# A change to a kernel

A Trainium2 kernel in raw Bass. Each change is traced through the code before it is run; then its result is given, and at the end why.

## The inputs

From the reference program:

~~~python
kernel_name = 'mk_adaln_ffn_d1_seqx_r4_6d815f'
~~~

The reference program's inputs, by name, type and shape:

~~~text
x: float32 [64, 64, 256]
cond_512: float32 [64, 128]
L0_cond_down_project: float32 [256, 64]
L0_cond_down_gamma: float32 [128, 64]
L0_cond_down_beta: float32 [128, 64]
L0_cond_up_project: float32 [64, 256]
L0_cond_up_gamma: float32 [128, 256]
L0_cond_up_beta: float32 [128, 256]
L0_ffn_attn_norm_w: float32 [256]
L0_ffn_ffn_norm_w: float32 [256]
L0_ffn_qkv_w: float32 [256, 1536]
L0_ffn_qkv_b: float32 [1536]
L0_ffn_proj_w: float32 [1024, 256]
L0_ffn_proj_b: float32 [256]
L0_ffn_attn_sink: float32 [16]
L0_ffn_gate_w: float32 [256, 32]
L0_ffn_gate_b: float32 [32]
L0_ffn_W_up: float32 [32, 256, 512]
L0_ffn_W_down: float32 [32, 256, 256]
~~~

## The kernel

This version passes the check below. Parts that the changes do not touch are left out, as marked.

~~~python
import collections
from contextlib import ExitStack
import numpy as np
import concourse.bass as bass
from concourse import mybir
from concourse.alu_op_type import AluOpType as ALU
F32, I32, U32, BF16 = mybir.dt.float32, mybir.dt.int32, mybir.dt.uint32, mybir.dt.bfloat16
U16 = mybir.dt.uint16
F32R = mybir.dt.float32r
ACT = mybir.ActivationFunctionType
AX = mybir.AxisListType
P = 128
NSEQ, T, D = 64, 64, 256
NTOK = NSEQ * T
CH = 64
H, KV, DH = 16, 4, 64
SINK_ROWS = 3 * 2
REP = H // KV
E, TOPK, DFF = 32, 4, 256
EPS = 1e-5
KC = D // P
FC = DFF // P
MT = 512
NM = NTOK // MT
MS = MT // T
TPM = MT // P
NT = NTOK // P
NPAIR = REP + 1
LIST = NTOK + 4 * P
LT = LIST // P
# ... lines 31 to 37 stand in the diff
FRONTS, BACKS = 4, 4
IN_BUFS, MID_BUFS = 3, 3
WE = KC * 2 * DFF + FC * D
NEG = -1e30
PRODUCTS = [(0, 0), (0, 1), (1, 0)]
CHUNK_PRODUCTS = [(c, a, b) for c in range(KC) for a, b in PRODUCTS]
ORDER = [REP, 0, 1, 2, 3]
NW, NU, NPAY, NG, NY, NC = 5, 3, 3, 10, 6, 4
ROWS_AHEAD = NG - 4
# ... lines 47 to 54 stand in the diff
        cond down up sums pair pair pair pair pair value down score up
    """, """
        score route_turn turn_prob score route_turn route_turn attend sums value project turn_prob
        pair route_turn score pair route_pick attend pair value project route_count pair pair
        turn_prob value attend value down project turn_prob score attend up project
# ... lines 60 to 116 left out
ROOTS = [(m, 0, TPM) for m in range(NM - 1)] + [(NM - 1, 0, 2), (NM - 1, 2, 3), (NM - 1, 3, 4)]
# ... lines 118 to 141 left out
    own = set(start + period + end)
# ... lines 143 to 154 left out
class Once:
    def __init__(self, engine):
        self.engine, self.passed = engine, {}
    def wait_ge(self, sem, value):
        if value > self.passed.get(sem.name, 0):
            self.engine.wait_ge(sem, value)
            self.passed[sem.name] = value
class Own:
    def __init__(self, sem):
        self.sem, self.count = sem, 0
    def mark(self, instruction):
        instruction.then_inc(self.sem, 1)
        self.count += 1
        return self.count
def by_seq(ap):
    return ap.rearrange("p (b s) -> p b s", s=T)
def program(nc, d):
    ctx = ExitStack()
    part1 = ExitStack()
    def sb(name, shape, dt=F32, stack=ctx):
        return stack.enter_context(nc.sbuf_tensor(name, shape, dt))
    def sem(name):
        return ctx.enter_context(nc.semaphore(name))
    lists = nc.dram_tensor("lists", (E * LIST + P, ROW), F32, kind="Internal").ap()
# ... lines 179 to 183 left out
    ident = sb("ident", [P, P])
# ... lines 185 to 222 left out
    ring_space = ring[:, :].bitcast(F32)
# ... lines 224 to 248 left out
    gexp = sb1("gexp", [P, TPM, TOPK])
    gsum = sb1("gsum", [P, 2, TPM])
    onehot = sb1("onehot", [P, TPM * TOPK, E])
    picked = sb1("picked", [P, TPM, E], BF16)
    rank = sb1("rank", [P, TPM, E])
    slot_f = sb1("slot_f", [P, TPM * TOPK])
    slot_i = [sb1(f"slot_i{i}", [P, TPM * TOPK], I32) for i in range(NPAY)]
    entry = [sb1(f"entry{i}", [P, TPM * TOPK, 4]) for i in range(NPAY)]
    q_space, rot_space = q_r[0][:, :, :, :].rearrange("p g a n -> p (g a n)"), rot[1][:, :, :].rearrange("p o n -> p (o n)")
    SIZE = TOPK * ROW
    put_rows = [sb1(f"put_rows{i}", [P, TOPK, ROW]) for i in range(NPUT)] + [
# ... lines 260 to 262 left out
    g_up, g_down, cond_t = start[:, 0:2 * D], start[:, 2 * D:2 * D + P], start[:, 640:640 + NSEQ]
# ... lines 264 to 266 left out
    whole_up = start_w[:, qk_size + v_size:qk_size + v_size + D]
# ... lines 268 to 270 left out
    chunks = [(whole, parts, slice(c * (size // KC), (c + 1) * (size // KC)))
              for whole, parts, size in ((whole_qk, parts_qk, qk_size), (whole_v, parts_v, v_size))
# ... lines 273 to 277 left out
    tiles_i = plan_space[:, 3 * E:4 * E].bitcast(I32)
# ... lines 279 to 282 left out
    first = sb("picks0", [P, NP, TOPK, D])
    pair_i = sb("pair_i", [P, NET], I32)
    twice = sb("twice", [P, NET])
    plan_list = sb("plan_list", [1, 2 * P], I32)
    plan_f = sb("plan_f", [1, 2 * P])
    plan_e = sb("plan_e", [1, 2 * P], I32)
# ... lines 289 to 295 stand in the diff
    mid = [sb(f"mid{i}", [P, DFF]) for i in range(MID_BUFS)]
# ... lines 297 to 303 stand in the diff
    front = [scores[:, 0, :], scores[:, 1, :], gbank[0][:, :], gbank[1][:, :]]
    back = [gbank[2][:, :], scores[:, 2, :], scores[:, 3, :], gbank[3][:, :]]
    plan_row = gbank[2][0:1, 0:2 * P]
    list_row = gbank[3][0:1, 0:2 * P]
    overlap_rows = scores[:, 2, 0:2 * P]
    s_vector = sem("s_vector")
    s_early, s_middle, s_late, s_fill, s_before = (sem(f"s_{n}") for n in ("early", "middle", "late", "fill", "before"))
    s_packed, s_tagged, s_plan_list = (sem(f"s_{n}") for n in ("packed", "tagged", "plan_list"))
    s_x_t = sem("s_x_t")
    s_rot = [sem(f"s_rot{i}") for i in range(3)]
    s_x2_row = [sem(f"s_x2_row{i}") for i in range(2 * TPM)]
    s_x_rows = [sem(f"s_x_rows{i}") for i in range(NC)]
    s_whole, s_lower_out = ([sem(f"{n}{i}") for i in range(NW)] for n in ("s_whole", "s_lower_out"))
    s_upper_out = [sem(f"s_upper_out{i}") for i in range(NU)]
    s_listed = [sem(f"s_listed{i}") for i in range(NPUT + NLATE)]
    s_rows_in = [sem(f"s_rows_in{i}") for i in range(NG)]
    s_put = [sem(f"s_put{i}") for i in range(NY)]
    s_weight = [sem(f"s_weight{i}") for i in range(RING)]
    s_wready, s_used, s_back, s_resid, s_out = (sem(f"s_{n}") for n in ("wready", "used", "back", "resid", "out"))
    s_picks = [sem(f"s_picks{i}") for i in range(NPICK)]
    (s_cond, s_down, s_up, s_ssq1, s_qk, s_v, s_scores, s_pt, s_pv, s_proj, s_x2_turn, s_gate,
     s_count) = (sem(f"s_{n}") for n in (
         "cond", "down", "up", "ssq1", "qk", "v", "scores", "pt", "pv", "proj", "x2_turn", "gate",
         "count"))
    s_plan_row, s_in_turn, s_ug, s_mid_turn = (
        sem(f"s_{n}") for n in ("plan_row", "in_turn", "ug", "mid_turn"))
    (s_c_in, s_d_mul, s_d_sum, s_u_mul, s_u_add, s_x0, s_scaled, s_w_split, s_consts_b, s_normed, s_h, s_q_mul,
     s_v_s, s_shift, s_norm, s_x2, s_glog, s_gsub, s_picked, s_filled, s_slot_i) = (
         sem(f"s_{n}") for n in (
             "c_in", "d_mul", "d_sum", "u_mul", "u_add", "x0", "scaled", "w_split", "consts_b", "normed", "h",
             "q_mul", "v_s", "shift", "norm", "x2", "glog", "gsub", "picked", "filled",
# ... lines 335 to 341 stand in the diff
         "act", "sq", "w_upper", "log1", "rms1", "h_upper", "exp", "sinkexp", "prob_t", "y", "ssq2", "log2", "rms2", "x2_t", "gexp",
         "upper"))
    s_in_upper, s_silu, s_rows_out = (sem(f"s_{n}") for n in ("in_upper", "silu", "rows_out"))
    s_memset, s_u_sum, s_q_add, s_lower = (sem(f"s_{n}") for n in ("memset", "u_sum", "q_add", "lower"))
    ONES = 1
    early = [
        (cond_t[:, :], d["cond_t"]), (g_down[:, 0:CH], d["g_down"]), (g_down[:, CH:P], d["b_down"]),
        (g_up[:, 0:D], d["g_up"]), (g_up[:, D:2 * D], d["b_up"]),
# ... lines 350 to 352 left out
    middle = [
# ... lines 354 to 357 left out
        (b_v[:, :], d["b_v"]), (ident[:, :], d["ident"]),
# ... lines 359 to 367 left out
    ]
    EARLY, MIDDLE, LATE = 16 * len(early), 16 * len(middle), 16 * len(late)
    FILL, BEFORE = 16 * (AHEAD + 1), 16 * E
    LAST = NT - 1
    put_at = [t % NPUT if t < NT - 2 * TPM else (NPUT + k if k < NLATE else (k - NLATE if k < NLATE + NPUT else k - NLATE))
# ... lines 373 to 378 stand in the diff
        w = Once(e)
        def load_x_t(m):
            if m:
                w.wait_ge(s_x0, KC * m)
                w.wait_ge(s_down, m)
# ... lines 384 to 397 left out
        def store_third(q):
            n, k = divmod(q, 3)
            at = slice(k * THIRD, (k + 1) * THIRD)
# ... lines 401 to 432 left out
        for name, k in steps_of("SP"):
# ... lines 434 to 449 left out
        def load_expert(n):
            r = n % RING
            e.dma_start(ring[:, r * 2 * WE:(r + 1) * 2 * WE].bitcast(F32).rearrange("p (h n) -> p h n", h=2),
                        w_parts[n].rearrange("h p n -> p h n")).then_inc(s_weight[r], 16)
        def say_ready(n):
            w.wait_ge(s_weight[n % RING], 16 * (n // RING + 1))
            e.sem_inc(s_wready, 1)
# ... lines 457 to 463 left out
        w.wait_ge(s_proj, NT)
        for n in range(1, RING):
            load_expert(n)
        for n in range(1, RING):
            say_ready(n)
# ... lines 469 to 474 stand in the diff
            used = e.value_load(ring_wait[0:1, n - RING:n - RING + 1], min_val=1, max_val=NET + 1)
# ... lines 476 to 496 stand in the diff
        e.memset(ones[:, :], 1.0)
        e.memset(ones_b[:, :], 1.0)
        e.memset(mask[:, :, :, :], 0.0)
        for i in range(2):
            e.memset(beside[i][:, :, :, :], 0.0)
        for i in range(NPAY):
            e.memset(entry[i][:, :, :], 0.0)
        for i in range(NPUT):
            e.memset(put_rows[i][:, :, D:ROW], 0.0)
        e.memset(eps[:, :], EPS).then_inc(s_memset, 1)
        def up(m):
            for c in range(KC):
# ... lines 509 to 511 left out
                e.tensor_tensor(t_mul[:, :], t_mul[:, :], t_add[:, :], ALU.add).then_inc(s_u_sum, 1)
# ... lines 513 to 515 left out
            for c in range(KC):
                w.wait_ge(s_u_sum, KC * m + c + 1)
                e.tensor_tensor(x0_t[m % 2][:, c, :], tmp[1][2 * c][:, :], x_t[:, c, :], ALU.add).then_inc(s_x0, 1)
        def pair(m, nth):
# ... lines 520 to 534 left out
            e.tensor_tensor(out[1], by_seq(t[2][:, :]), by_seq(t[3][:, :]), ALU.add).then_inc(s_q_add, 1)
        def put(n):
            t, k = divmod(n, TOPK)
# ... lines 538 to 542 left out
            e.indirect_dma_start(
                out=lists, out_offset=bass.IndirectOffsetOnAxis(ap=slot_i[r % NPAY][:, s * TOPK + k:s * TOPK + k + 1], axis=0),
# ... lines 545 to 558 left out
        def scatter(i):
            w.wait_ge(s_rows_out, i + 1)
            e.indirect_dma_start(
                out=pick_rows, out_offset=bass.IndirectOffsetOnAxis(ap=pair_i[:, i:i + 1], axis=0),
                in_=rows_out[i % NY][:, :], in_offset=None, bounds_check=PAIRS - 1, oob_is_err=False).then_inc(
# ... lines 564 to 569 stand in the diff
        def take(b):
            if freed[b]:
                w.wait_ge(*freed[b])
            return gbank[b]
        def cond(banks):
# ... lines 575 to 629 left out
        def score(t):
# ... lines 631 to 635 left out
            half = [slice(go * DH, (go + 1) * DH) for go in range(2)]
# ... lines 637 to 711 left out
        def route_count(r, banks):
            _, lo, hi = ROOTS[r]
# ... lines 714 to 752 left out
        w.wait_ge(s_x2, NT)
        w.wait_ge(s_x2_t, NT)
# ... lines 755 to 766 left out
        e.sem_inc(s_used, 1)
        w.wait_ge(s_late, LATE)
        _, at = nc.values_load_multi_w_load_instructions(
# ... lines 770 to 783 left out
        def load_slots(k):
            _, slots[k] = nc.values_load_multi_w_load_instructions(
                plan_slot[0:1, k * BATCH:(k + 1) * BATCH], engines=[mybir.EngineType.PE], min_val=0,
                max_val=(RING - 1) * 2 * WE,
                skip_runtime_bounds_check_because="the plan holds ring offsets and expert numbers")
        def load_readies(k):
            _, readies[k] = nc.values_load_multi_w_load_instructions(
                plan_wait[0:1, k * BATCH:(k + 1) * BATCH], engines=[mybir.EngineType.PE], min_val=1, max_val=E,
# ... lines 792 to 804 left out
        def turn_mid(i):
            bank = back[i % BACKS]
            w.wait_ge(s_mid, i + 1)
            for c in range(FC):
                ins = e.transpose(bank[:, c * P:(c + 1) * P], mid[i % MID_BUFS][:, c * P:(c + 1) * P], ident[:, :])
            ins.then_inc(s_mid_turn, 1)
        def expert_down(i):
            out, at = back[i % BACKS][:, D:2 * D], slot_of[i][0]
            w.wait_ge(s_mid_parts, i + 1)
            for k, (c, x, y) in enumerate(CHUNK_PRODUCTS):
                if k == 1 and i + 2 >= BACKS:
                    w.wait_ge(s_rows_out, i + 2 - BACKS + 1)
                ins = e.matmul(out, mid_parts[i % 2][x][:, c, :],
                               ring[:, bass.ds(at + y * WE + KC * 2 * DFF + c * D, D)],
                               start=k == 0, stop=k == len(CHUNK_PRODUCTS) - 1)
            ins.then_inc(s_used, 1)
        w.wait_ge(s_norm, NT)
        w.wait_ge(s_v_s, NT)
# ... lines 823 to 827 left out
        for i in range(NET + 3):
            if i == 5:
                w.wait_ge(s_plan_list, 1)
            if 2 <= i < NET + 2:
                turn_mid(i - 2)
            if i < NET:
                ready = slot(i)[1]
                if 0 < i < NET - 2:
# ... lines 836 to 840 left out
                    turn_in(2)
            if i % BATCH == BATCH - 3 and i + 3 < NET:
                load_slots(i // BATCH + 1)
            if i % BATCH == BATCH - 2 and i + 2 < NET:
                load_readies(i // BATCH + 1)
# ... lines 846 to 861 stand in the diff
        for dst, src in early[0::2]:
            e.dma_start(dst, src).then_inc(s_early, 16)
        for dst, src in middle[0::2]:
            e.dma_start(dst, src).then_inc(s_middle, 16)
        def cond():
            w.wait_ge(s_early, EARLY)
            e.activation(w_up[:, 0, :], whole_up, ACT.Copy).then_inc(s_up_upper, 1)
# ... lines 869 to 878 left out
        def weights():
            for n, (whole, parts, at) in enumerate(chunks):
                w.wait_ge(s_scaled, n + 1)
                e.activation(parts[:, 0, at], whole[:, at], ACT.Copy).then_inc(s_w_upper, 1)
        def root2(r):
            m, lo, hi = ROOTS[r]
            w.wait_ge(s_ssq2, TPM * m + hi)
            e.activation(ssq[m % 2][:, lo:hi], ssq[m % 2][:, lo:hi], ACT.Ln, bias=eps[:, 0:1], scale=1.0 / D).then_inc(
# ... lines 887 to 891 left out
        def norm1_sums(m, banks):
            bank = gbank[banks[0]]
            w.wait_ge(s_ssq1, m + 1)
            w.wait_ge(s_memset, ONES)
            e.activation(bank[:, :], bank[:, :], ACT.Ln, bias=eps[:, 0:1], scale=1.0 / D).then_inc(s_log1, 1)
            w.wait_ge(s_log1, m + 1)
            e.activation(bank[:, :], bank[:, :], ACT.Exp, scale=-0.5).then_inc(s_rms1, 1)
        def norm1_apply(m):
            for c in range(KC):
# ... lines 901 to 903 left out
                e.activation(h_t[m % 2][:, 0, c, :], tmp[0][c][:, :], ACT.Copy).then_inc(s_h_upper, 1)
# ... lines 905 to 909 left out
        def turn_prob(t, banks):
            for hb in range(2):
# ... lines 912 to 914 left out
                e.activation(prob_t[:, 2 * hb:2 * hb + 2, :], gbank[banks[hb]][:, :].rearrange("p (g n) -> p g n", g=2),
                             ACT.Copy).then_inc(s_prob_t, 1)
        def attend(t, banks):
# ... lines 918 to 920 left out
            for b in range(2):
                e.activation(y_t[:, :, :, b, :].rearrange("p g j s -> p (g j) s"),
                             gbank[banks[b]][:, :].rearrange("p (c s) -> p c s", s=T), ACT.Copy).then_inc(s_y, 1)
# ... lines 924 to 931 left out
        def route_turn(t, banks):
# ... lines 933 to 936 left out
            e.activation(x2_t[:, :, at], gbank[banks[0]][:, 0:D].rearrange("p (c n) -> p c n", c=KC), ACT.Copy).then_inc(
# ... lines 938 to 942 left out
        def put_rows_free(t):
            if put_at[t] in put_at[:t]:
                w.wait_ge(*listed(max(u for u in range(t) if put_at[u] == put_at[t])))
            elif put_at[t] >= NPUT:
                w.wait_ge(s_scores, NT - TPM)
# ... lines 948 to 951 left out
        def pack(t):
# ... lines 953 to 955 left out
            e.activation(put_rows[put_at[t]][:, :, 0:D], x2[m % 2][:, s, :].unsqueeze(1).to_broadcast([P, TOPK, D]),
                         ACT.Copy).then_inc(s_packed, 1)
        def tag(t):
# ... lines 959 to 961 left out
            e.activation(put_rows[put_at[t]][:, :, D:D + 4], entry[r % NPAY][:, s * TOPK:(s + 1) * TOPK, :],
                         ACT.Copy).then_inc(s_tagged, 1)
        def split(q):
# ... lines 965 to 968 left out
            e.activation(w_upper[q % NU], w_third[q % NW].bitcast(F32), ACT.Copy).then_inc(s_upper, 1)
# ... lines 970 to 1003 left out
        def load_x_rows(c):
            if c == 0:
                w.wait_ge(s_back, 16)
            if c >= NC:
                w.wait_ge(s_resid, c - NC + 1)
            e.dma_start(x_rows[c % NC], d["x"][c * NX * P:(c + 1) * NX * P, :].rearrange("(t p) n -> p t n", p=P)).then_inc(
                s_x_rows[c % NC], 16)
        def turn_in(i):
            w.wait_ge(s_in_turn, i + 1)
            for c in range(KC):
                if c == 1 and i - 5 >= NY:
                    w.wait_ge(s_put[(i - 5) % NY], 16 * ((i - 5) // NY))
# ... lines 1016 to 1018 left out
        def expert_up(i):
            w.wait_ge(s_ug, i + 1)
            e.activation(silu[i % 2][:, :], front[i % FRONTS][:, DFF:2 * DFF], ACT.Silu,
                         scale=rows_in[i % NG][:, D + 2:D + 3]).then_inc(s_silu, 1)
        def expert_down(i):
            if i >= NY:
                w.wait_ge(s_put[i % NY], 16 * (i // NY))
            w.wait_ge(s_used, i + 2)
            e.activation(rows_out[i % NY][:, :], back[i % BACKS][:, D:2 * D], ACT.Copy,
                         scale=rows_in[i % NG][:, D + 1:D + 2]).then_inc(s_rows_out, 1)
        row_at = {}
        def load_row_at(k):
            _, row_at[k] = nc.values_load_multi_w_load_instructions(
                plan_list[0:1, k * BATCH:(k + 1) * BATCH], engines=[mybir.EngineType.Activation], min_val=0,
                max_val=E * LIST * ROW, skip_runtime_bounds_check_because="the plan holds places of list tiles")
        def load_rows(i):
            if i >= NG:
                w.wait_ge(s_rows_out, i - NG + 1)
            if i < AHEAD:
                rows = lists[i * LIST + P:i * LIST + 2 * P, :]
            else:
                rows = lists_flat[bass.ds(row_at[i // BATCH][i % BATCH], P * ROW)].rearrange("(p w) -> p w", w=ROW)
            e.dma_start(rows_in[i % NG][:, :], rows).then_inc(s_rows_in[i % NG], 16)
        for t in sorted(max(u for u in range(NT) if put_at[u] == b) for b in range(NPUT + NLATE)):
            w.wait_ge(*listed(t))
        for i in range(AHEAD):
# ... lines 1045 to 1048 left out
        for i in range(AHEAD, ROWS_AHEAD):
# ... lines 1050 to 1052 left out
        for i in range(NET + 3):
            if 0 < i < NET - 2:
                turn_in(i + 2)
            if i < NET:
                expert_up(i)
            if i == 0:
                turn_in(2)
            if i >= 3:
                expert_down(i - 3)
            if (i + ROWS_AHEAD) % BATCH == 0 and i + ROWS_AHEAD < NET:
                load_row_at((i + ROWS_AHEAD) // BATCH)
            if i + ROWS_AHEAD < NET:
# ... lines 1065 to 1079 stand in the diff
            bank = gbank[banks[0]]
            w.wait_ge(s_cond, 1)
            e.tensor_copy(c_down[:, :], bank[:, 0:NSEQ]).then_inc(s_c_in, 1)
            e.tensor_copy(c_up[:, :, :], bank[:, NSEQ:5 * NSEQ].rearrange("p (c n) -> p c n", c=4)).then_inc(s_c_in, 1)
            w.wait_ge(s_memset, ONES)
# ... lines 1085 to 1087 left out
        def down(m, banks):
            bank = gbank[banks[0]]
            _, d_add, d_sum, _ = tmp[0]
            seqs = slice(m * MS, (m + 1) * MS)
# ... lines 1092 to 1095 left out
            e.tensor_tensor(by_seq(bank[0:CH, :]), by_seq(bank[0:CH, :]),
                            c_down[0:CH, seqs].unsqueeze(2).to_broadcast([CH, MS, T]), ALU.mult)
            e.tensor_tensor(by_seq(d_add[0:CH, :]), by_seq(bank[CH:P, :]),
                            c_down[CH:P, seqs].unsqueeze(2).to_broadcast([CH, MS, T]), ALU.mult).then_inc(s_d_mul, 1)
            w.wait_ge(s_d_mul, m + 1)
            e.tensor_tensor(d_sum[0:CH, :], bank[0:CH, :], d_add[0:CH, :], ALU.add).then_inc(s_d_sum, 1)
# ... lines 1102 to 1109 left out
        def up(m, banks):
            seqs = slice(m * MS, (m + 1) * MS)
# ... lines 1112 to 1114 left out
            for c in range(KC):
                t_mul, t_add = tmp[1][2 * c], tmp[1][2 * c + 1]
                w.wait_ge(s_up, (KC + 1) * m + c + 1)
                e.tensor_tensor(by_seq(t_mul[:, :]), by_seq(gbank[banks[c]][:, :]),
                                c_up[:, c, seqs].unsqueeze(2).to_broadcast([P, MS, T]), ALU.mult).then_inc(s_u_mul, 1)
                w.wait_ge(s_up, (KC + 1) * (m + 1))
                e.tensor_tensor(by_seq(t_add[:, :]), by_seq(gbank[banks[KC]][:, :]),
                                c_up[:, KC + c, seqs].unsqueeze(2).to_broadcast([P, MS, T]), ALU.mult).then_inc(s_u_add, 1)
        def weights():
            w.wait_ge(s_middle, MIDDLE)
            for n, (whole, parts, at) in enumerate(chunks):
                e.tensor_scalar(whole[:, at], whole[:, at], norm1_w[:, n % KC:n % KC + 1], None, ALU.mult).then_inc(s_scaled, 1)
            for n, (whole, parts, at) in enumerate(chunks):
                w.wait_ge(s_w_upper, n + 1)
                e.tensor_tensor(parts[:, 1, at], whole[:, at], parts[:, 0, at].bitcast(F32), ALU.subtract).then_inc(
                    s_w_split, 1)
        def constants():
# ... lines 1132 to 1150 left out
            for k in range(2):
                w.wait_ge(s_vector, got)
                got = own.mark(e.scalar_tensor_tensor(out=sink_left[at, 2, :], in0=sink_b[at, k, :], scalar=sink_part[at, k:k + 1],
# ... lines 1154 to 1157 left out
        def norm1_apply(m, banks):
            w.wait_ge(s_rms1, m + 1)
            for c in range(KC):
                e.tensor_tensor(tmp[0][c][:, :], x0_t[m % 2][:, c, :], gbank[banks[0]][:, :], ALU.mult).then_inc(s_normed, 1)
# ... lines 1162 to 1166 left out
        def pair(m, nth, banks):
# ... lines 1168 to 1173 left out
            for n, o, sine in ((0, 0, 0), (2, 0, 1), (1, 1, 1), (3, 1, 0)):
                w.wait_ge(s_qk, 2 * (NPAIR * m + nth) + o + 1)
                e.scalar_tensor_tensor(
                    out=by_seq(t[n][:, :]), in0=by_seq(gbank[banks[o]][:, :]), scalar=b_qk[:, 2 * j + o:2 * j + o + 1],
                    in1=rope[:, trig + sine:trig + sine + 1, :].to_broadcast([P, MS, T]), op0=ALU.add,
                    op1=ALU.mult).then_inc(s_q_mul, 1)
        def value(t, banks):
# ... lines 1181 to 1183 left out
            e.tensor_tensor(v_s[t % 2][:, :], gbank[banks[0]][:, 0:KV * DH], b_v[:, :], ALU.add).then_inc(s_v_s, 1)
# ... lines 1185 to 1194 left out
        def softmax_b(t):
# ... lines 1196 to 1208 left out
            e.tensor_tensor(pr[:, :, :], score_view(t), st[:, 4, :].unsqueeze(2).to_broadcast([P, 16, T]),
                            ALU.mult).then_inc(s_norm, 1)
        def project(t, banks):
# ... lines 1212 to 1217 left out
            e.tensor_tensor(x2[m % 2][:, s, :], gbank[banks[0]][:, 0:D], b_o[:, :], ALU.add).then_inc(s_x2, 1)
        def route_pick(r, banks):
# ... lines 1220 to 1245 left out
            with nc.allow_low_precision("sums of 0 and 1"):
                e.tensor_reduce(picked[:, 0:n, :], onehot[:, 0:n * TOPK, :].rearrange("p (s k) n -> p s n k", k=TOPK),
                                axis=AX.X, op=ALU.add).then_inc(s_picked, 1)
        ranked = {}
        def route_count(r, banks):
# ... lines 1251 to 1258 left out
            e.tensor_tensor(filled[:, :], filled[:, :], bank[:, n * E:(n + 1) * E], ALU.add).then_inc(s_filled, 1)
# ... lines 1260 to 1319 left out
        got = own.mark(e.tensor_tensor(tiles_f[0][:, :], filled[:, :], list_base[:, :], ALU.subtract))
# ... lines 1321 to 1327 left out
        got = own.mark(e.scalar_tensor_tensor(out=tiles_i[:, :], in0=expert_no[:, :], scalar=1.0, in1=tiles_i[:, :],
# ... lines 1329 to 1334 left out
        while 1 << steps_up < E:
# ... lines 1336 to 1339 left out
            got = own.mark(e.tensor_tensor(b[:, by:E], a[:, by:E], a[:, 0:E - by], ALU.add))
            steps_up += 1
        ends, ends_done = tiles_f[steps_up % 2], got
        w.wait_ge(s_vector, ends_done)
        got = own.mark(e.tensor_tensor(
            ended[:, :, :], ends[:, :].unsqueeze(1).to_broadcast([P, 2, E]),
# ... lines 1346 to 1348 left out
        products = own.mark(e.tensor_tensor(
            ended_n[:, :, :], ended[:, :, :], tiles_n[:, :].unsqueeze(1).to_broadcast([P, 2, E]), ALU.mult))
        steps_to = own.mark(e.tensor_tensor(
            ended_to[:, :, :], ended[:, :, :], step_to[:, :].unsqueeze(1).to_broadcast([P, 2, E]), ALU.mult))
        of_expert = own.mark(e.tensor_reduce(of_tile[:, 0, :], ended[:, :, :], axis=AX.X, op=ALU.add))
        w.wait_ge(s_vector, products)
        got = own.mark(e.tensor_reduce(of_tile[:, 1, :], ended_n[:, :, :], axis=AX.X, op=ALU.add))
        w.wait_ge(s_vector, steps_to)
        last_row = own.mark(e.tensor_reduce(of_tile[:, 4, :], ended_to[:, :, :], axis=AX.X, op=ALU.add))
        w.wait_ge(s_vector, got)
        got = own.mark(e.tensor_tensor(of_tile[:, 1, :], tile_no[:, 0:2], of_tile[:, 1, :], ALU.subtract))
        w.wait_ge(s_vector, last_row)
        last_row = own.mark(e.tensor_scalar(of_tile[:, 4, :], of_tile[:, 4, :], filled[:, 0:1], float(-P), ALU.add, ALU.add))
        w.wait_ge(s_vector, got)
        got = own.mark(e.scalar_tensor_tensor(out=of_tile[:, 2, :], in0=of_tile[:, 0, :], scalar=float(LT),
                                              in1=of_tile[:, 1, :], op0=ALU.mult, op1=ALU.add))
        w.wait_ge(s_vector, got)
        got = own.mark(e.tensor_scalar(of_tile[:, 2, :], of_tile[:, 2, :], float(P), float(2 * P), ALU.mult, ALU.add))
# ... lines 1367 to 1371 left out
        e.tensor_scalar(of_tile[:, 3, :], of_tile[:, 0, :], float(E - 1), None, ALU.min).then_inc(s_expert, 1)
        assert RING == 4
# ... lines 1374 to 1377 left out
        w.wait_ge(s_vector, got)
        got = own.mark(e.tensor_scalar(plan_f[:, :], plan_e[:, :], -float(RING), None, ALU.mult))
        w.wait_ge(s_vector, got)
        got = own.mark(e.tensor_tensor(plan_f[:, :], plan_f[:, :], plan_row, ALU.add))
        w.wait_ge(s_vector, got)
# ... lines 1383 to 1389 stand in the diff
        masked = own.mark(e.tensor_scalar(twice[:, AHEAD:NET], overlap_rows[:, AHEAD:NET], tile_no[:, 2:3], float(PAIRS),
                                          ALU.is_gt, ALU.mult))
        w.wait_ge(s_vector, masked)
        def turn_in(i):
            w.wait_ge(s_in_upper, i + 1)
            e.tensor_tensor(pair_i[:, i:i + 1], rows_in[i % NG][:, D:D + 1], twice[:, i:i + 1], ALU.add)
            for c in range(KC):
                ins = e.scalar_tensor_tensor(
                    out=in_parts[i % IN_BUFS][1][:, c, :], in0=front[i % FRONTS][:, c * P:(c + 1) * P],
                    scalar=norm2_w[:, c:c + 1], in1=in_parts[i % IN_BUFS][0][:, c, :].bitcast(F32), op0=ALU.mult,
                    op1=ALU.subtract)
            ins.then_inc(s_in_lower, 1)
        def expert_mid(i):
            w.wait_ge(s_silu, i + 1)
            e.scalar_tensor_tensor(out=mid[i % MID_BUFS][:, :], in0=front[i % FRONTS][:, 0:DFF],
                                   scalar=rows_in[i % NG][:, D + 2:D + 3],
                                   in1=silu[i % 2][:, :], op0=ALU.mult, op1=ALU.mult).then_inc(s_mid, 1)
        def turn_mid(i):
            upper, lower = mid_parts[i % 2]
            turned = back[i % BACKS][:, 0:D].rearrange("p (c n) -> p c n", c=FC)
            w.wait_ge(s_mid_turn, i + 1)
# ... lines 1411 to 1416 stand in the diff
            e.tensor_tensor(resid[:, c * NX:(c + 1) * NX, :], resid[:, c * NX:(c + 1) * NX, :], x_rows[c % NC],
                            ALU.add).then_inc(s_resid, 1)
        turn_in(0)
        turn_in(1)
        for i in range(NET + 2):
            if i >= 2:
                turn_mid(i - 2)
            if 0 < i < NET - 2:
                turn_in(i + 2)
            if i < NET:
                expert_mid(i)
            if i == 0:
# ... lines 1429 to 1444 stand in the diff
        @block.sync
        def _(e):
            sync_program(e)
        @block.scalar
        def _(e):
            scalar_program(e)
        @block.vector
        def _(e):
            vector_program(e)
        @block.gpsimd
        def _(e):
            gpsimd_program(e)
        @block.tensor
        def _(e):
            tensor_program(e)
def _constants():
    f = np.float32
    p = np.arange(P)
    pos = np.arange(T, dtype=f) / f(32.0)
    inv = (f(1.0) / np.power(f(150000.0), np.arange(0, DH, 2, dtype=f) / f(DH))).astype(f)
    angle = (pos[:, None] * inv[None, :]).astype(f)
    cos, sin = np.cos(angle).T[p % 32], np.sin(angle).T[p % 32]
    scale = f(DH ** -0.5)
    unused = np.zeros((P, ROW), f)
    unused[:, D] = PAIRS + p
    mask_rows = np.zeros((P, P), f)
    mask_rows[0:T] = np.tile(np.eye(T, dtype=f), (1, 2))
    mask_rows[T:T + SINK_ROWS] = np.tile(np.repeat(np.eye(2, dtype=f), T, axis=1), (3, 1))
    return {
        "rope": np.stack([cos * scale, sin * scale, cos, sin], 1).astype(f),
        "causal": np.where(np.arange(T)[None, :] > np.arange(T)[:, None], f(NEG), f(0)).astype(f),
        "mask_rows": mask_rows,
        "sink_part": np.repeat(np.eye(3, dtype=f), 2, axis=0),
        "ident": np.eye(P, dtype=f),
        "earlier": (p[:, None] < p[None, :]).astype(f),
        "expert_no": np.tile(np.arange(E, dtype=f), (P, 1)),
        "list_base": np.tile(np.arange(E, dtype=f) * LIST + P, (P, 1)),
        "pair_no": (TOPK * (P * np.arange(TPM)[None, :, None] + p[:, None, None])
                    + np.arange(TOPK)[None, None, :]).reshape(P, TPM * TOPK).astype(f),
        "list_begin": np.tile(np.arange(E, dtype=f) * LIST + P + P * (np.arange(E) < AHEAD), (P, 1)).astype(f),
# ... lines 1485 to 1490 stand in the diff
    from concourse.bass_utils import run_bass_kernel_spmd
    a = {n: np.asarray(v) for n, v in inputs.items()}
    wide = lambda v: np.ascontiguousarray(np.broadcast_to(v, (P, v.shape[-1])))
    cols = []
    for j in range(NPAIR):
        for o in range(2):
            for g in range(KV):
                head = (REP * g + j) * DH if j < REP else H * DH + g * DH
                cols += list(head + 2 * np.arange(DH // 2) + o)
    cols = np.array(cols)
    qkv_w, qkv_b = a["L0_ffn_qkv_w"], a["L0_ffn_qkv_b"]
    rows = np.concatenate([(REP * (2 * gp + go) + j) * DH + np.arange(DH)
                           for gp in range(2) for j in range(REP) for go in range(2)])
    heads = np.array([[REP * (2 * gp + go) + 2 * pa + q for go in range(2) for gp in range(2) for pa in range(2)
                       for _ in range(2)] for q in range(2)])
    arrays = {
        "x": a["x"].reshape(NTOK, D),
# ... lines 1508 to 1511 left out
        "w_down": a["L0_cond_down_project"], "w_up": np.concatenate([a["L0_cond_up_project"]] * 2),
# ... lines 1513 to 1516 left out
        "w_o": a["L0_ffn_proj_w"][rows], "b_o": wide(a["L0_ffn_proj_b"]),
        "sink": a["L0_ffn_attn_sink"][np.tile(heads, (3, 1))],
# ... lines 1519 to 1524 left out
    for name, v in arrays.items():
        v = np.ascontiguousarray(v)
        sent["in_" + name] = v
        d[name] = nc.dram_tensor("in_" + name, v.shape, mybir.dt.from_np(v.dtype), kind="ExternalInput").ap()
    d["out"] = nc.dram_tensor("out_0", (NTOK, D), F32, kind="ExternalOutput").ap()
# ... lines 1530 to 1532 left out
~~~

## The check

Each version is built for the chip and then run in the instruction-level simulator with its race detector on. The run must end, and the outputs must be finite and agree with the reference within bounds. A version can fail by a data race, a semaphore race, a deadlock, NaN or inf, wrong values, a read of memory that it has not written, or a refusal by the build. The simulator fills memory that was never written with NaN and refuses most reads of bytes that still belong to an earlier tile. The race detector takes semaphore waits and drains, with what follows from them, as order. Queue order serves between TensorE's matmuls and transposes, except in the row-tile case below; on another engine it does not order a compute instruction's write after an earlier compute instruction's read, whatever the distance. It also counts as data races, when nothing orders them, two engines on one PSUM bank and 32-partition quadrant, reads included; two matmuls from different row tiles of one tiling mode into one bank and quadrant; and two Pool instructions in which different Q7 cores both read or both write the same 16 partitions, the cores being counted from each operand's start partition. A wait on an engine's compute instruction covers its earlier compute instructions. Most reads of SBUF or PSUM bytes last written under another tensor's name are refused, padding included.

## Change 1, to the kernel above

~~~diff
--- before.py
+++ after.py
@@ -31,7 +31,7 @@
 LINE = 16
 ROW = D + LINE
 PAIRS = NTOK * TOPK
-AHEAD = 1
+AHEAD = 3
 NET = PAIRS // P + E - 1 + (AHEAD - 1)
 NET2 = 4 * -(-(NET - P) // 4)
 RING = 4
@@ -47,8 +47,10 @@
 NPUT, NLATE = 2, 4
 NP = 4
 PARTS = NT // NP
-NPICK = 5
+NPICK = 7
+SUMS = [(3, 1, 0), (3, 1, 0), (1, 2, 1), (2, 1, 1), (2, 1, 1), (1, 2, 1), (2, 1, 1), (3, 1, 0)]
 BATCH = 8
+PUTS = -(-NET // NY)
 NX, XSTEP = 4, 12
 ORDERS = {
     "PE": ("""
@@ -289,7 +291,10 @@
     plan_slot = sb("plan_slot", [1, 2 * P], I32)
     plan_wait = sb("plan_wait", [1, 2 * P], U16)
     ring_wait = sb("ring_wait", [1, E], I32)
-    all_out = sb("all_out", [1, 1], I32)
+    put_no = sb("put_no", [1, NY, PUTS])
+    put_tiles = sb("put_tiles", [1, NY, PUTS])
+    put_count = sb("put_count", [1, NY])
+    put_wait = sb("put_wait", [1, NY], I32)
     rows_in = [sb(f"rows_in{i}", [P, ROW]) for i in range(NG)]
     in_parts = [[sb(f"in_part{i}{h}", [P, KC, P], F32R) for h in range(2)] for i in range(IN_BUFS)]
     silu = [sb(f"silu{i}", [P, DFF]) for i in range(2)]
@@ -297,7 +302,10 @@
     mid_parts = [[sb(f"mid_part{i}{h}", [P, FC, P], F32R) for h in range(2)] for i in range(2)]
     resid = sb("resid", [P, NT, D])
     rows_out = [sb(f"rows_out{i}", [P, D]) for i in range(NY)]
-    picks = [first] + [sb(f"picks{i}", [P, NP, TOPK, D]) for i in range(1, NPICK)]
+    picks = [first] + [sb(f"picks{i}", [P, NP, TOPK, D]) for i in range(1, NPICK - 2)]
+    picks += [ring_space[:, i * NP * TOPK * D:(i + 1) * NP * TOPK * D].rearrange("p (t k n) -> p t k n", t=NP, k=TOPK)
+              for i in range(2)]
+    assert 2 * NP * TOPK * D <= (E - 1) % RING * 2 * WE
     x_rows = [picks[1][:, c, :, :] for c in range(NC)]
     gbank = [ctx.enter_context(nc.psum_tensor(f"gbank{i}", [P, 512], F32)) for i in range(GBANKS)]
     scores = ctx.enter_context(nc.psum_tensor("scores", [P, 4, 512], F32))
@@ -335,7 +343,9 @@
              "slot_i"))
     (s_expert, s_ring_wait, s_plan, s_in_lower, s_mid, s_mid_parts, s_final) = (
         sem(f"s_{n}") for n in ("expert", "ring_wait", "plan", "in_lower", "mid", "mid_parts", "final"))
-    s_sum, s_summed = sem("s_sum"), sem("s_summed")
+    s_sum, s_summed, s_tile_sum, s_put_no, s_put_wait = (
+        sem(f"s_{n}") for n in ("sum", "summed", "tile_sum", "put_no", "put_wait"))
+    s_third_half, s_third_whole, s_third_sum = (sem(f"s_third_{n}") for n in ("half", "whole", "sum"))
     s_act_upper, s_up_upper, s_up_split = sem("s_act_upper"), sem("s_up_upper"), sem("s_up_split")
     (s_act, s_sq, s_w_upper, s_log1, s_rms1, s_h_upper, s_exp, s_sinkexp, s_prob_t, s_y, s_ssq2, s_log2, s_rms2, s_x2_t, s_gexp,
      s_upper) = (sem(f"s_{n}") for n in (
@@ -373,6 +383,8 @@
               for t in range(NT) for k in [t - (NT - 2 * TPM)]]
     def listed(t):
         return s_listed[put_at[t]], 16 * TOPK * put_at[:t + 1].count(put_at[t])
+    by_tensor = [(c, n + k) for c, (n, by_pe, _) in enumerate(SUMS) for k in range(by_pe)]
+    thirds = [sum(by_pool for _, _, by_pool in SUMS[:c + 1]) for c in range(PARTS)]
     def score_view(t):
         return scores[:, 2 * (t % 2):2 * (t % 2) + 2, :].rearrange("p h (c k) -> p (h c) k", k=T)
     def sync_program(e):
@@ -469,6 +481,7 @@
         w.wait_ge(s_ug, 1)
         for k in range(2 * TPM):
             w.wait_ge(s_x2_row[(LAST - k) % (2 * TPM)], 16 * ((LAST - k) // (2 * TPM) + 1))
+        e.dma_start(put_no[:, :, :], d["put_no"]).then_inc(s_put_no, 16)
         e.dma_start(resid[:, :, :], x2_rows.rearrange("(t p) n -> p t n", p=P)).then_inc(s_back, 16)
         w.wait_ge(s_ring_wait, 1)
         for n in range(RING, E):
@@ -476,21 +489,30 @@
             e.wait_ge(s_used, used)
             load_expert(n)
             say_ready(n)
+        w.wait_ge(s_put_wait, 1)
+        _, puts = nc.values_load_multi_w_load_instructions(
+            put_wait[0:1, 0:NY], engines=[mybir.EngineType.SP], min_val=16, max_val=16 * PUTS)
         w.wait_ge(s_resid, NT // NX)
-        rows = e.value_load(all_out[0:1, 0:1], min_val=NY + 1, max_val=NET + NY)
-        e.wait_ge(s_rows_out, rows)
+        for k in range(NY):
+            e.wait_ge(s_put[k], puts[k])
         for c in range(PARTS):
             if c >= NPICK:
                 w.wait_ge(s_final, c - NPICK + 1)
                 w.wait_ge(s_sum, c - NPICK + 1)
+                w.wait_ge(s_third_sum, thirds[c - NPICK])
             e.dma_start(picks[c % NPICK][:, :, :, :],
                         pick_rows[c * NP * P * TOPK:(c + 1) * NP * P * TOPK, :].rearrange("(t p k) n -> p t k n", p=P, k=TOPK)
                         ).then_inc(s_picks[c % NPICK], 16)
         for c in range(PARTS):
+            n = SUMS[c][0]
             w.wait_ge(s_final, c + 1)
-            e.dma_start(d["out"][c * NP * P:(c * NP + NP - 1) * P, :].rearrange("(t p) n -> p t n", p=P),
-                        resid[:, c * NP:c * NP + NP - 1, :]).then_inc(s_out, 16)
-        w.wait_ge(s_out, 16 * 2 * PARTS)
+            e.dma_start(d["out"][c * NP * P:(c * NP + n) * P, :].rearrange("(t p) n -> p t n", p=P),
+                        resid[:, c * NP:c * NP + n, :]).then_inc(s_out, 16)
+            if SUMS[c][2]:
+                t = c * NP + NP - 1
+                w.wait_ge(s_third_sum, thirds[c])
+                e.dma_start(d["out"][t * P:(t + 1) * P, :], resid[:, t, :]).then_inc(s_out, 16)
+        w.wait_ge(s_out, 16 * sum(1 + by_pe + by_pool for _, by_pe, by_pool in SUMS))
     def gpsimd_program(e):
         w = Once(e)
         e.memset(w_down_ones[:, :, CH:P], 1.0)
@@ -564,6 +586,19 @@
                     s_put[i % NY], 16)
         for i in range(NET):
             scatter(i)
+        for c in range(PARTS):
+            if SUMS[c][2]:
+                pk, t = picks[c % NPICK], NP - 1
+                w.wait_ge(s_picks[c % NPICK], 16 * (c // NPICK + 1))
+                w.wait_ge(s_resid, NT // NX)
+                e.tensor_tensor(pk[:, t, 0:2, :], pk[:, t, 0:2, :], pk[:, t, 2:4, :], ALU.add).then_inc(s_third_half, 1)
+                w.wait_ge(s_third_half, thirds[c])
+                e.tensor_tensor(pk[:, t, 0, :], pk[:, t, 0, :], pk[:, t, 1, :], ALU.add).then_inc(s_third_whole, 1)
+                w.wait_ge(s_third_whole, thirds[c])
+                e.tensor_tensor(resid[:, c * NP + t, :], resid[:, c * NP + t, :], pk[:, t, 0, :], ALU.add).then_inc(
+                    s_third_sum, 1)
+        for k in range(NY):
+            w.wait_ge(s_put[(NET - 1 - k) % NY], 16 * ((NET - 1 - k) // NY + 1))
     def tensor_program(e):
         w = Once(e)
         freed = [None] * GBANKS
@@ -846,16 +881,18 @@
             if i >= 3:
                 expert_down(i - 3)
         w.wait_ge(s_mid, NET)
-        for c in range(PARTS):
-            bank, t = gbank[c % 2][:, 0:D], c * NP + NP - 1
-            if c >= 2:
-                w.wait_ge(s_summed, c - 1)
+        for n, (c, t) in enumerate(by_tensor):
+            bank = gbank[n % 2][:, 0:D]
+            if n >= 2:
+                w.wait_ge(s_summed, n - 1)
             w.wait_ge(s_resid, NT // NX)
-            e.matmul(bank, ident[:, :], resid[:, t, :], start=True, stop=False)
+            e.matmul(bank, ident[:, :], resid[:, c * NP + t, :], start=True, stop=False)
             w.wait_ge(s_picks[c % NPICK], 16 * (c // NPICK + 1))
             for k in range(TOPK):
-                ins = e.matmul(bank, ident[:, :], picks[c % NPICK][:, NP - 1, k, :], start=False, stop=k == TOPK - 1)
-            ins.then_inc(s_sum, 1)
+                ins = e.matmul(bank, ident[:, :], picks[c % NPICK][:, t, k, :], start=False, stop=k == TOPK - 1)
+            ins.then_inc(s_tile_sum, 1)
+            if n + 1 == len(by_tensor) or by_tensor[n + 1][0] != c:
+                e.sem_inc(s_sum, 1)
     def scalar_program(e):
         w = Once(e)
         e.preload_act_table_set("natural_log_exp_and_others")
@@ -1065,15 +1102,11 @@
                 load_rows(i + ROWS_AHEAD)
             if i % XSTEP == 0 and 2 <= i // XSTEP < 2 + NT // NX:
                 load_x_rows(i // XSTEP - 2)
-        for k in range(NY):
-            w.wait_ge(s_put[(NET - 1 - k) % NY], 16 * ((NET - 1 - k) // NY + 1))
-        e.sem_inc(s_rows_out, NY)
-        for c in range(PARTS):
-            t = c * NP + NP - 1
-            w.wait_ge(s_sum, c + 1)
-            e.activation(resid[:, t, :], gbank[c % 2][:, 0:D], ACT.Copy).then_inc(s_summed, 1)
-            w.wait_ge(s_summed, c + 1)
-            e.dma_start(d["out"][t * P:(t + 1) * P, :], resid[:, t, :]).then_inc(s_out, 16)
+        for n, (c, t) in enumerate(by_tensor):
+            w.wait_ge(s_tile_sum, n + 1)
+            e.activation(resid[:, c * NP + t, :], gbank[n % 2][:, 0:D], ACT.Copy).then_inc(s_summed, 1)
+            w.wait_ge(s_summed, n + 1)
+            e.dma_start(d["out"][(c * NP + t) * P:(c * NP + t + 1) * P, :], resid[:, c * NP + t, :]).then_inc(s_out, 16)
     def vector_program(e):
         w, own = Once(e), Own(s_vector)
         def cond(banks):
@@ -1383,7 +1416,6 @@
         e.tensor_scalar(plan_slot[:, :], plan_f[:, :], float(2 * WE), None, ALU.mult).then_inc(s_plan, 1)
         e.tensor_scalar(plan_wait[:, :], plan_row, 1.0, None, ALU.add).then_inc(s_plan, 1)
         e.tensor_scalar(plan_list[:, :], list_row, float(ROW), None, ALU.mult).then_inc(s_plan_list, 1)
-        e.tensor_scalar(all_out[:, :], ends[0:1, E - 1:E], float(AHEAD + NY), None, ALU.add)
         e.tensor_scalar(ring_wait[:, :], ends[0:1, :], float(AHEAD + 1), None, ALU.add).then_inc(s_ring_wait, 1)
         w.wait_ge(s_plan_row, 2)
         e.memset(twice[:, 0:AHEAD], 0.0)
@@ -1411,6 +1443,14 @@
             got = own.mark(e.tensor_copy(upper[:, :, :], turned))
             w.wait_ge(s_vector, got)
             e.tensor_tensor(lower[:, :, :], turned, upper[:, :, :].bitcast(F32), ALU.subtract).then_inc(s_mid_parts, 1)
+        def put_waits():
+            w.wait_ge(s_put_no, 16)
+            below = own.mark(e.tensor_scalar(put_tiles[:, :, :], put_no[:, :, :], ends[0:1, E - 1:E], 16.0, ALU.is_lt,
+                                             ALU.mult))
+            w.wait_ge(s_vector, below)
+            below = own.mark(e.tensor_reduce(put_count[:, :], put_tiles[:, :, :], axis=AX.X, op=ALU.add))
+            w.wait_ge(s_vector, below)
+            e.tensor_copy(put_wait[:, :], put_count[:, :]).then_inc(s_put_wait, 1)
         def residual(c):
             w.wait_ge(s_back, 16)
             w.wait_ge(s_x_rows[c % NC], 16 * (c // NC + 1))
@@ -1429,16 +1469,19 @@
                 turn_in(2)
             if i % XSTEP == 0 and 3 <= i // XSTEP < 3 + NT // NX:
                 residual(i // XSTEP - 3)
+            if i == XSTEP:
+                put_waits()
         for c in range(PARTS):
             pk = picks[c % NPICK]
             w.wait_ge(s_picks[c % NPICK], 16 * (c // NPICK + 1))
-            at = slice(c * NP, c * NP + NP - 1)
-            half = own.mark(e.tensor_tensor(pk[:, 0:NP - 1, 0:2, :], pk[:, 0:NP - 1, 0:2, :], pk[:, 0:NP - 1, 2:4, :], ALU.add))
+            n = SUMS[c][0]
+            at = slice(c * NP, c * NP + n)
+            half = own.mark(e.tensor_tensor(pk[:, 0:n, 0:2, :], pk[:, 0:n, 0:2, :], pk[:, 0:n, 2:4, :], ALU.add))
             w.wait_ge(s_vector, half)
-            whole = own.mark(e.tensor_tensor(pk[:, 0:NP - 1, 0, :], pk[:, 0:NP - 1, 0, :], pk[:, 0:NP - 1, 1, :], ALU.add))
+            whole = own.mark(e.tensor_tensor(pk[:, 0:n, 0, :], pk[:, 0:n, 0, :], pk[:, 0:n, 1, :], ALU.add))
             w.wait_ge(s_back, 16)
             w.wait_ge(s_vector, whole)
-            e.tensor_tensor(resid[:, at, :], resid[:, at, :], pk[:, 0:NP - 1, 0, :], ALU.add).then_inc(s_final, 1)
+            e.tensor_tensor(resid[:, at, :], resid[:, at, :], pk[:, 0:n, 0, :], ALU.add).then_inc(s_final, 1)
     banks_for = banks_of()
     with ctx:
         block = ctx.enter_context(nc.Block())
@@ -1485,6 +1528,7 @@
         "tile_no": np.concatenate([np.maximum(np.stack([p, p + P], 1) - AHEAD, 0), p[:, None]], 1).astype(f),
         "begun_slot": (2 * WE * np.arange(AHEAD, dtype=np.int32))[None, :],
         "fill_rows": unused,
+        "put_no": (np.arange(NY)[:, None] + NY * np.arange(PUTS)[None, :] - AHEAD)[None].astype(f),
     }
 def kernel(**inputs):
     import concourse.bacc as bacc
~~~

### Trace

1. Hunks in order.
 - `AHEAD` 1→3 alters `NET`, `NET2`, `FILL`, the begun rows and `tile_no`.
 - `NPICK` becomes 7; `SUMS` and `PUTS` are new.
 - `all_out` gives way to `put_no`, `put_tiles`, `put_count`, `put_wait`.
 - `picks[5]` and `picks[6]` become views of `ring_space`.
 - Semaphores `s_tile_sum`, `s_put_no`, `s_put_wait` and three `s_third_*` are added; `by_tensor` and `thirds` are new.
 - SP loads `put_no`, waits on `s_put[k]` with register values, and stores in new shares.
 - Pool sums tile 3 of some parts and takes the final `s_put` waits.
 - PE sums over `by_tensor`, with `s_tile_sum` on the matmul and a `sem_inc` of `s_sum`.
 - ACT loses its final six `s_put` waits and the `sem_inc(s_rows_out, NY)`.
 - DVE gains `put_waits` at i=12 and sums n tiles a part. `put_no` joins the constants.

2. Sizes. `PAIRS`=16384, so `NET`=128+31+2=161, `NET2`=4*ceil(33/4)=36, `PUTS`=ceil(161/6)=27. Batches reach column 168, within the 256 columns of `plan_slot`. The rows in `put_no` have shape (1,6,27), equal to the tensor.

3. Does AHEAD=3 break the plan? `tile_no`, `list_begin`, `begun_slot`, `twice[:, 0:AHEAD]` and `ring_wait` all follow `AHEAD`. Expert 0 ends with tile index `ends[0]+2`. `s_used` begins at 1 and gains one per tile, so it then holds `ends[0]+4`, which is the `float(AHEAD + 1)` wait. Expert 4 is therefore loaded only after expert 0's last read. The line with `in0=expert_no[:, :], scalar=1.0` has its operators left out. A minimum of one tile for each expert after 0 would account for the `(AHEAD - 1)` in `NET`, but that line is not decided by the print. The offset of `of_tile[:, 2]` is also partly left out. The begun tiles read `lists[i * LIST + P:...]` for i=0,1,2 and experts 1 to 3 are loaded after `s_proj`, so slots 0 to 2 exist.

4. Does the new put wait count the right tiles? Entry (k,j) is k+6j-3, compared with `ends[0:1, E - 1:E]` by `is_lt`, so a tile counts when k+6j < total+3. With total 140 there are 143 real tiles: k=0 counts j=0..23, giving 24*16=384; k=5 counts i=5..137 by 6, giving 23*16=368. Those are the counts `scatter` reaches. The next scatter of one k needs `s_rows_out`, and ACT's `expert_down(i)` waits for the former `s_put`, so two increments never compete for one value. The bounds 16 and 432 hold.

5. Who wrote `ends` when it is read at i=12? The old `all_out` read stood among the planning lines; the new one is later. `tiles_f` is defined in lines left out, near `plan_space`. Tensors freed with `part1` could be covered by `resid`, whose load follows `s_ug`. The allocation order puts `first = sb("picks0"...` straight after the planning views, and `picks0` is written only after `w.wait_ge(s_put_wait, 1)`. That suggests the bytes survive, but the defining lines are missing, so this is a residual risk.

6. Operands in `put_waits`: fp32 input, a [1,1] fp32 pointer scalar, immediate 16.0; a reduce to fp32; a copy to int32. Each step waits on `s_vector` for its predecessor. `put_no` arrives by DMA and is waited with `s_put_no` 16. SP issues it after `s_ug`, before the expert loop; DVE needs it at i=12. PE's first trip precedes both, so no cycle forms.

7. Ring aliasing. `WE`=1024+512=1536, a slot is 3072 words. Two parts take 8192 words, in slots 0 to 2, which end at 9216. Do padding tiles still read there? After the real tiles the expert is `min(E-1)`=31, slot 3, words 9216 to 12287. Experts 28 to 30 are finished because SP waited `s_put` for every real tile, which leads through `s_rows_out` and `s_used` to the PE. The earlier ring loads were waited in `say_ready`. The overlay is disjoint from every later read.

8. Shares. `SUMS` rows total 4 each. `by_tensor` has 10 entries; part 2 gives PE tiles 1 and 2, DVE tile 0, Pool tile 3. `thirds`=[0,0,1,2,3,4,5,5]. Pool's three adds are separated by waits on `s_third_half` and `s_third_whole` with 1 at part 2 and 5 at part 6. All operands are SBUF, start at partition 0 and lie in tile 3, disjoint from the others. `s_resid` 8 matches 32/4 chunks. SP stores after `s_third_sum` reaches `thirds[c]`.

9. PE banks: n=0 uses gbank 0, n=1 gbank 1, n=2 waits `s_summed` 1, n=9 waits 8. ACT waits `s_tile_sum` n+1. `s_mid` NET, waited before the loop, covers the DVE reads of `front`, and ACT's Silu through `s_silu`. Part 5's two tiles are n=6 and 7, in different banks.

10. Reload of `picks[0]` for c=7: SP waits `s_final` 1, `s_sum` 1 and `thirds[0]`=0. Is `s_sum` a completion of the matmuls that read `picks[0]`? It now comes from `e.sem_inc(s_sum, 1)` behind `ins.then_inc(s_tile_sum, 1)`. The Trainium skill's page "PSUM — Partial Sum Buffer" warns that a sequencer-only increment can fire before the earlier matmul completes. On hardware that is a thin guarantee. The check, however, states that a wait on an engine's compute instruction covers its earlier compute instructions, and `sem_inc` is an instruction in PE's stream. Under that rule the read is ordered before the DMA; whether the detector treats this increment so is the weak point.

11. `s_out`: SP issues 8 + 5, ACT 10, in all 23, and the wait is 16*sum(1+by_pe+by_pool) = 16*(8+10+5). It agrees. Pool's final loop takes over the six `s_put` waits removed from ACT, and nothing else used the extra `NY` on `s_rows_out`, since `all_out` has gone with its wait.

12. Space: the `put_*` tensors add about 1.4 KB a partition and the two added pick buffers none. The full total cannot be formed.

13. Weighing. No printed line gives a certain fault. The riskiest access is the c=7 DMA into `picks[0]`, closed by `w.wait_ge(s_sum, c - NPICK + 1)` under the check's rule on earlier instructions; next come the late read of `ends` and the unseen AHEAD lines. The forecast is a pass, with a data race at the `sem_inc` as the main alternative.

Verdict before the run: it passes the check (chance of passing: 66 in 100).

### Result

The version failed with a data race.

~~~text
RaceCondition: Single-core race (core 0)
WRITE(picks0) without proper synchronization with prior op READ(picks0) which is PE instruction #5487, but this WRITE is only synchronized with PE instructions through #5473. The current op is SDMA packets on HWDGE queue of SP (qSPDynamicHW) engines 0,1,2,3,4,5,6,7,8,9,10,11,12,13,14,15 (#491 on engine 0).
Prior Instruction I-24864 :  PE Matmult wait:S[s_picks0]>=16 out=[dt.float32@gbank0_set:[[512, 128], [1, 256]]] in=[dt.float32@picks0_set+3072:[[4096, 128], [1, 256]], dt.float32@ident_set:[[128, 128], [1, 128]]] start_tensor_calc=False stop_tensor_calc=False tile_size=(128, 128) tile_position=(0, 0) 
Current Instruction I-1234 :  SP DMACopy wait:S[s_sum]>=1 out=[dt.float32@picks0_set:[[4096, 128], [1024, 4], [1, 1024]]] in=[dt.float32@pick_rows_set+3670016:[[1024, 128], [131072, 4], [1, 1024]]] queue=qSPDynamicHW mode=Copy oob_is_err=True cce_op=AluOpType.bypass single_packet=False ant_dge_precooked=True  update:S[s_picks0]+=16
~~~

## Trying a fix

Step 10 names this fault: the c=7 write of `picks0` (I-1234) waits `s_sum`>=1, but `e.sem_inc(s_sum, 1)` orders PE only through #5473, not the matmul read #5487. The matmul's own `s_tile_sum` must carry the order, counted through part c - `NPICK`.

~~~diff
--- before.py
+++ after.py
@@ -499,5 +499,5 @@
             if c >= NPICK:
                 w.wait_ge(s_final, c - NPICK + 1)
-                w.wait_ge(s_sum, c - NPICK + 1)
+                w.wait_ge(s_tile_sum, sum(by_pe for _, by_pe, _ in SUMS[:c - NPICK + 1]))
                 w.wait_ge(s_third_sum, thirds[c - NPICK])
             e.dma_start(picks[c % NPICK][:, :, :, :],
@@ -892,6 +892,4 @@
                 ins = e.matmul(bank, ident[:, :], picks[c % NPICK][:, t, k, :], start=False, stop=k == TOPK - 1)
             ins.then_inc(s_tile_sum, 1)
-            if n + 1 == len(by_tensor) or by_tensor[n + 1][0] != c:
-                e.sem_inc(s_sum, 1)
     def scalar_program(e):
         w = Once(e)
~~~

At c=7 the wait is `s_tile_sum`>=1, raised by the last matmul that reads tile 3 of `picks0`; part 0 has only that PE tile. Later PE increments follow the counted one, and ACT's waits keep their counts. `s_sum` stays declared but unused, and no space is added. The `s_final` wait still covers DVE, and Pool takes no tile of part 0. The remaining risk is a fault in the last sums or stores that the stop at c=7 hid. Chance of passing: 88 in 100.

The patched version passed the check.

The run confirms that `s_tile_sum` orders the c=7 reload; the patched version was not run on a chip. The patch cures the fault. It gives up no share of the sums and no buffer, and leaves only the unused name `s_sum`. The phrase "The matmul's own `s_tile_sum`" is wrong for #5487: that matmul is k=0 and carries no increment. The increment sits on the k=3 matmul of the tile, and covers the earlier one.

## Why change 1 failed

The deciding rule is on the Trainium skill's PSUM page: the sequencer waits only until prior instructions are dispatched, so a standalone increment is no completion signal for a matmul. Before the change, `ins.then_inc(s_sum, 1)` sat on the part's last matmul and protected the reload. `s_final` covers only the DVE, whose share of part 0 is tiles 0 to 2. By the page, a chip is exposed too: the DMA may overwrite picks still being read.

The trace in hindsight. Step 10 went wrong. It found the exact pair and cited the page that calls such an increment unsafe. It then closed the suspicion by treating `sem_inc` as an engine instruction, so that "a wait on an engine's compute instruction covers its earlier compute instructions" would apply. That was assumed. The page separates engine instructions from sequencer-only ones, with semaphore operations among the latter. Step 13 repeated the same closure and ranked the race as an alternative.

The late read of `ends` in step 5 is unchanged in the patched version, which passed, so it was not a fault under the check.

To carry over. A standalone `sem_inc` behind an engine instruction does not signal that instruction's completion, unless a wait on that completion or a drain stands before it. When an increment moves to such a place, check every buffer that the waiter then overwrites or reads.
